# A change to a kernel

A Trainium2 kernel in Tile. Each change is traced through the code before it is run; then its result is given, and at the end why.

## The inputs

From the reference program:

~~~python
kernel_name = 'mk_adaln_d2_jaxref_r8_8990a8'
~~~

The reference program's inputs, by name, type and shape:

~~~text
L0_attn_hidden_states: float32 [4, 1024, 128]
L0_attn_Wq: float32 [128, 1024]
L0_attn_Wk: float32 [128, 256]
L0_attn_Wv: float32 [128, 256]
L0_attn_Wo: float32 [1024, 128]
L0_ffn_gate_w: float32 [8, 128]
L0_ffn_w1: float32 [8, 128, 352]
L0_ffn_w2: float32 [8, 176, 128]
L0_c: float32 [4, 128]
L0_wmod: float32 [128, 768]
L1_attn_W_in: float32 [128, 256]
L1_attn_conv_w: float32 [128, 1, 4]
L1_attn_conv_b: float32 [128]
L1_attn_W_xproj: float32 [128, 33]
L1_attn_log_A: float32 [128, 16]
L1_attn_D_param: float32 [128]
L1_attn_W_out: float32 [128, 128]
L1_ffn_router_w: float32 [128, 8]
L1_ffn_w1: float32 [8, 128, 512]
L1_ffn_w2: float32 [8, 512, 128]
L1_ffn_bias: float32 [1, 1, 128]
L1_c: float32 [4, 128]
L1_wmod: float32 [128, 768]
~~~

## The kernel

This version passes the check below. Parts that the changes do not touch are left out, as marked.

~~~python
import itertools
from contextlib import ExitStack, nullcontext
import numpy as np
import concourse.bass as bass
import concourse.tile as tile
from concourse import mybir
from concourse.masks import make_identity
from concourse._compat import with_exitstack
F32 = mybir.dt.float32
I32 = mybir.dt.int32
AF = mybir.ActivationFunctionType
ALU = mybir.AluOpType
AX = mybir.AxisListType
PSUM = bass.MemoryType.PSUM
P = 128
B, S, D = 4, 1024, 128
NT = B * S // P
TB = S // P
# ... lines 19 to 21 left out
QG = 32
LN_EPS = 1e-5
NE = 8
NST = 16
NCH = 16
NFC = 4
CAP = B * S // NE
NSLOT = NE * CAP
NB = 2 * S // P + NE - 1
# ... lines 31 to 34 left out
NL = TB // 2
NLB = 2 * NL + NE - 1
# ... lines 37 to 39 left out
def adaln_two_layers(ctx: ExitStack, tc: tile.TileContext, I: dict, out: bass.AP):
    nc = tc.nc
    cst = ctx.enter_context(tc.tile_pool(name="cst", bufs=1))
    sm = ctx.enter_context(tc.tile_pool(name="sm", bufs=2))
# ... lines 44 to 57 left out
    for j in range(0, P, QG):
        rows = causal[j : j + QG]
# ... lines 60 to 62 left out
    before = cst.tile([P, P], F32, name="before")
# ... lines 64 to 66 left out
    first = cst.tile([P, 1, NE], F32, name="first")
# ... lines 68 to 73 left out
    with tc.tile_pool(name="mw", bufs=1) as mw, tc.tile_pool(name="mps", bufs=2, space=PSUM) as mps:
        for l in range(2):
# ... lines 76 to 88 left out
            def rows(m, name):
# ... lines 90 to 95 left out
            for m in (2, 5):
                pr = rows(m, f"gp{l}{m}")
                raw = mw.tile([P, B, D], F32, tag="raw", bufs=2, name=f"raw{l}{m}")
                nc.vector.tensor_copy(raw, pr)
                size = mw.tile([P, B, D], F32, tag="size", bufs=2, name=f"size{l}{m}")
                nc.vector.scalar_tensor_tensor(size, raw, -1.0, raw, ALU.mult, ALU.max)
                nc.vector.tensor_scalar(size, size, 0.25, None, ALU.max)
                nc.vector.tensor_scalar(raw, raw, 0.0, 2.0, ALU.is_ge, ALU.mult)
                g = cst.tile([P, B, D], F32, name=f"gate{l}{m}")
                nc.vector.scalar_tensor_tensor(g, raw, -1.0, size, ALU.add, ALU.mult)
                gate.append(g)
    gate_a0, gate_b0, gate_a1, gate_b1 = gate
    def drained(steps):
        while True:
            try:
                next(steps)
            except StopIteration as end:
                return end.value
    def norm_steps(t0, nt, dst, on_act=True):
        mv = sm.tile([P, TB, 2], F32, tag="ln_mv", name="ln_mv")[:, :nt]
        for t in range(nt):
            st = sm.tile([P, 6], F32, tag="ln_st", bufs=4, name="ln_st")
            nc.vector.bn_stats(st, x[:, t0 + t, :])
            nc.vector.bn_aggr(mv[:, t, :], st)
            if t % 2 == 1:
                yield
        ve = sm.tile([P, TB], F32, tag="ln_ve", name="ln_ve")[:, :nt]
        nc.vector.tensor_scalar(ve, mv[:, :, 1], LN_EPS, None, ALU.add)
        r0 = sm.tile([P, TB], F32, tag="ln_r0", name="ln_r0")[:, :nt]
# ... lines 125 to 130 stand in the diff
        nc.vector.tensor_scalar(r1, r1, -0.5, 1.5, ALU.mult, ALU.add)
        nc.vector.tensor_mul(r1, r1, r0)
        if not on_act:
            for t in range(nt):
                nc.vector.tensor_scalar(
                    dst[:, t, :], x[:, t0 + t, :], mv[:, t, 0:1], r1[:, t : t + 1], ALU.subtract, ALU.mult
# ... lines 137 to 139 left out
        nc.vector.scalar_tensor_tensor(away, mv[:, :, 0], -1.0, r1, ALU.mult, ALU.mult)
        yield
        for t in range(nt):
            nc.scalar.activation(
                dst[:, t, :], x[:, t0 + t, :], AF.Identity, bias=away[:, t : t + 1], scale=r1[:, t : t + 1]
# ... lines 145 to 147 left out
    def feature_steps(src, dst, ps, scale, shift, on_act=True, tag="m"):
        for g in range(src.shape[1] // 4):
            tp = ps.tile([P, 512], F32, tag=tag, name="tp")
            for q in range(4):
                nc.tensor.transpose(tp[:, q * P : (q + 1) * P], src[:, 4 * g + q, :], ident)
            d = dst[:, g * 512 : (g + 1) * 512]
            if on_act:
                nc.scalar.activation(d, tp, AF.Identity, bias=shift, scale=scale)
            else:
                nc.vector.tensor_scalar(d, tp, scale, shift, ALU.mult, ALU.add)
            yield
    def add_gated(t, po, g, b):
        u = sm.tile([P, D], F32, tag="gated", bufs=3, name="gated")
# ... lines 161 to 168 left out
    def top2_steps(logits, pool):
        nt = logits.shape[1]
        wide = [P, nt, NE]
# ... lines 172 to 188 left out
        for r in range(2):
# ... lines 190 to 192 left out
            nc.vector.tensor_mul(key, key, first.to_broadcast(wide))
            nc.vector.tensor_reduce(km, key, AX.X, ALU.max)
            nc.vector.tensor_tensor(oh, key, over(km), ALU.is_equal)
            if r == 0:
                nc.vector.scalar_tensor_tensor(s, oh, -4.0, s, ALU.mult, ALU.add)
            found.append((mr, oh))
# ... lines 199 to 205 left out
    f_in = [nc.dram_tensor(f"blocks_in{b}", [NB * P, D], F32, kind="Internal").ap() for b in range(B)]
    f_out = [nc.dram_tensor(f"blocks_out{b}", [NB * P, D], F32, kind="Internal").ap() for b in range(B)]
    keep = ctx.enter_context(tc.tile_pool(name="keep", bufs=1))
# ... lines 209 to 211 left out
    with tc.tile_pool(name="cw", bufs=1) as cw:
        m_x = cw.tile([P, 1, D], F32, name="m_x")
        nc.scalar.dma_start(m_x[:, 0, :], I["m_in"][:, :D])
        nc.scalar.dma_start(conv_in.rearrange("p k d -> p (k d)"), I["m_cwT"].to_broadcast([P, 4 * D]))
        nc.vector.tensor_mul(conv_in, conv_in, m_x.to_broadcast([P, 4, D]))
    loads = []
    def load_block(pool, bufs, tag, table, expert, j):
        w = pool.tile([P, I[table].shape[2]], F32, tag=tag, bufs=bufs, name=tag)
        with tc.issue_after(loads[-1].ins) if loads else nullcontext():
# ... lines 221 to 237 stand in the diff
                    out=y,
                    out_offset=None,
# ... lines 240 to 250 stand in the diff
                ins,
                other.name,
                mybir.DependencyInfo(mybir.DependencyClass.Sync, mybir.DependencyReason.DATA),
                reason=reason,
            )
    def scatter(group, out, at, in_, fill):
        ins = nc.gpsimd.indirect_dma_start(
            out=out, out_offset=bass.IndirectOffsetOnAxis(ap=at, axis=0), in_=in_, in_offset=None
        ).ins
        if group:
            tc.declare_no_dep(ins, group=group[0], reason="different rows")
        else:
            group.append(f"rows of {ins.name}")
        tc.add_to_no_dep_group(group[0], ins)
        after_all(ins, fill, "zeros")
        group.append(ins)
    def behind(read, group):
        after_all(read.ins, group[1:], "scattered rows")
    kept, arrived, zeros = {}, {}, []
    hT0 = keep.tile([P, S + 3], F32, name="hT0")
    nc.gpsimd.memset(hT0[:, 0:3], 0.0)
    after = keep.tile([P, NE, TB], F32, tag="after", bufs=1, name="after")
    number = keep.tile([P, NB, NE], F32, tag="number", bufs=1, name="number")
    for n in range(TB):
# ... lines 275 to 283 stand in the diff
        blocks = pool.tile([P, NE], F32, tag="f_blocks", bufs=1, name="f_blocks")
        nc.vector.tensor_reduce(blocks, over, AX.X, ALU.add)
        upto = pool.tile([P, NE], F32, tag="f_upto", bufs=1, name="f_upto")
        nc.vector.tensor_tensor_scan(upto, ones[:, :NE], blocks, 0.0, ALU.mult, ALU.add)
        yield
        past = pool.tile([P, NB, NE], F32, tag="f_past", bufs=1, name="f_past")[:, :nb]
        nc.vector.tensor_tensor(past, number[:, :nb], upto.unsqueeze(1).to_broadcast([P, nb, NE]), ALU.is_ge)
        which = pool.tile([P, NB], F32, tag="f_which", bufs=1, name="f_which")[:, :nb]
        nc.vector.tensor_reduce(which, past, AX.X, ALU.add)
        return blocks, upto, which
    def sort_tokens(b, kept, pool, ps, tag, xtag="fxn", bank="m"):
        xn = pool.tile([P, TB, D], F32, tag=xtag, bufs=1, name="fxn")
        yield from norm_steps(b * TB, TB, xn)
        hT = pool.tile([P, S], F32, tag=tag, bufs=1, name="fhT")
        yield from feature_steps(xn, hT, ps, modT[0][:, 4, b : b + 1], modT[0][:, 3, b : b + 1], tag=bank)
        pl = ps.tile([P, TB, NE], F32, tag=bank, name="fpl")
# ... lines 300 to 306 left out
        pin = ps.tile([P, TB + 1, NE], F32, tag=bank, name="fpin")
# ... lines 308 to 316 left out
        nc.vector.scalar_tensor_tensor(z, m1, 1e-20, m2, ALU.add, ALU.add)
# ... lines 318 to 322 left out
        blocks, upto, which = yield from find_blocks(pin[:, TB, :], NB, sm)
        expert = keep.tile([P, NB], I32, tag=f"f_expert{b}", name="f_expert")
        nc.vector.tensor_scalar(expert, which, float(NE - 1), None, ALU.min)
        yield
        nc.vector.tensor_tensor(upto, upto, blocks, ALU.subtract)
        pos = sm.tile([P, TB, NE], F32, tag="f_pos", bufs=1, name="f_pos")
        nc.vector.scalar_tensor_tensor(
            pos, upto.unsqueeze(1).to_broadcast([P, TB, NE]), float(P), pin[:, :TB, :], ALU.mult, ALU.add
# ... lines 331 to 333 left out
        placei = keep.tile([P, 2, TB], I32, tag=f"f_placei{b}", name="f_placei")
        for k, oh in enumerate((oh1, oh2)):
            nc.vector.tensor_mul(oh, oh, pos)
            nc.vector.tensor_reduce(place[:, k], oh, AX.X, ALU.add)
            yield
        nc.vector.tensor_copy(placei, place)
        kept[b] = expert, placei, w
        arrived[b] = []
# ... lines 342 to 350 stand in the diff
            self.held = []
            self.load(0)
        def load(self, n):
            rows_in = f_in[self.b].rearrange("(q p) d -> p q d", p=P)
            m = min(3, NB - 3 * n)
            self.xe = self.pool.tile([P, 3, D], F32, tag="fxe", name="fxe")
            behind(nc.sync.dma_start(self.xe[:, :m], rows_in[:, 3 * n : 3 * n + m]), arrived[self.b])
        def turn(self, n):
            m = min(3, NB - 3 * n)
            tp = self.ps[0].tile([P, 3, P], F32, tag=self.ps[1], name="ftp")
            for r in range(m):
                nc.tensor.transpose(tp[:, r], self.xe[:, r], ident)
            self.xT = self.pool.tile([P, 3, P], F32, tag="fxT", bufs=1, name="fxT")
            shift, scale = modT[0][:, 3, self.b : self.b + 1], modT[0][:, 4, self.b : self.b + 1]
            nc.scalar.activation(self.xT[:, :m], tp[:, :m], AF.Identity, bias=shift, scale=scale)
# ... lines 366 to 373 stand in the diff
            for c in range(3):
# ... lines 375 to 395 stand in the diff
            if r == 2 or j + 1 == NB:
                rows_out = f_out[self.b].rearrange("(q p) d -> p q d", p=P)
                nc.sync.dma_start(rows_out[:, j - r : j + 1], self.ye[:, : r + 1])
    with ExitStack() as es:
        aw = es.enter_context(tc.tile_pool(name="aw", bufs=1))
        ab = es.enter_context(tc.tile_pool(name="ab", bufs=2))
        ps_sc = es.enter_context(tc.tile_pool(name="ps_sc", bufs=2, space=PSUM))
        ps_pt = es.enter_context(tc.tile_pool(name="ps_pt", bufs=2, space=PSUM))
        ps_po = es.enter_context(tc.tile_pool(name="ps_po", bufs=1, space=PSUM))
        ps_m = es.enter_context(tc.tile_pool(name="ps_m", bufs=1, space=PSUM))
# ... lines 406 to 415 left out
        for slots in f_in + xd + [g_in]:
            flat = slots.rearrange("(p r) d -> p (r d)", p=P)
            zeros.append([])
            for at in range(0, flat.shape[1], 512):
                n = min(512, flat.shape[1] - at)
                zeros[-1].append(nc.sync.dma_start(flat[:, at : at + n], mask[:, :n]).ins)
        def rotated(w, chunk, hT, dst):
# ... lines 423 to 426 left out
            for g in range(2):
                tok = slice(g * 512, (g + 1) * 512)
# ... lines 429 to 437 left out
        def features(b):
            xn = ab.tile([P, TB, D], F32, tag="xn", bufs=1, name="xn")
            drained(norm_steps(b * TB, TB, xn, on_act=False))
            hT = ab.tile([P, S], F32, tag="hT", bufs=1, name="hT")
            drained(feature_steps(xn, hT, ps_m, modT[0][:, 1, b : b + 1], modT[0][:, 0, b : b + 1], on_act=False))
            return hT
        def values(hT):
            v = ab.tile([P, TB, 4 * HD], F32, tag="v", bufs=1, name="v")
            for t in range(TB):
                pv = ps_m.tile([P, 4 * HD], F32, tag="m", name="pv")
                mm(nc, pv, hT[:, t * P : (t + 1) * P], wv)
                nc.scalar.copy(v[:, t, :], pv)
            return v
# ... lines 451 to 467 left out
        def probabilities(i, g, q, k, pr):
# ... lines 469 to 488 left out
            last = len(parts) - 1
# ... lines 490 to 534 left out
        rest = aw.tile([P, 2, P], F32, name="rest")
# ... lines 536 to 540 left out
        class Steps:
            def __init__(self, steps, n):
                self.steps, self.n = steps, n
            def take(self, n):
                for _ in range(min(n, self.n)):
                    next(self.steps)
                    self.n -= 1
        order = [7, 0, 6, 1, 5, 2, 4, 3]
        stages = [(b, c) for b in range(B) for c in range(2)]
        waiting = Steps(None, 0)
        blocks = None
        hT = features(0)
        made = []
        for _ in project(0, hT, made):
            pass
        for at, (b, c) in enumerate(stages):
# ... lines 557 to 560 left out
            sorting = sort_tokens(b - 1, kept, ab, ps_m, "xn") if c == 0 and b > 0 else iter(())
            back = first_returns(b - 2, ab, 2) if c == 1 and b > 1 else iter(())
            early = first_features() if (b, c) == stages[-1] else iter(())
            for n, i in enumerate(order):
                if n == 5 and at + 1 < len(stages):
                    if c == 1:
                        hT = features(b + 1)
                    made = []
# ... lines 569 to 571 left out
                pr = [
                    ab.tile([P, 4, keys], F32, tag=f"pr{hp}{int(long)}", bufs=1, name=f"pr{hp}") for hp in range(2)
# ... lines 574 to 576 left out
                for g in range(4):
                    if blocks is not None:
                        if g == 0:
                            blocks.turn(n)
                        else:
                            blocks.second(3 * n + g - 1)
                    probabilities(i, g, q, k, pr)
                    if blocks is not None and g < 3:
                        blocks.first(3 * n + g)
                    waiting.take(-(-waiting.n // (4 - g)))
                    if n > 5 and g % 2 == 1 or n == 7 and g == 0:
                        coming.take(1)
                    if n > 1:
                        next(sorting, None)
                        next(sorting, None)
                next(back, None)
                next(early, None)
                next(early, None)
                waiting = Steps(second_half(b, c, i, pr, v), i + 2)
            drained(sorting)
            drained(back)
            drained(early)
            blocks = None
            if c == 0 and b > 0:
                blocks = Blocks(b - 1, ab, (ps_m, "m"), [(ps_m, "m")], rest)
        waiting.take(TB + 1)
    w1l = ctx.enter_context(tc.tile_pool(name="w1l", bufs=1))
    m_gate = w1l.tile([P, D], F32, name="m_gate")
    nc.sync.dma_start(m_gate, I["m_in"][:, D:])
    m_B = load(w1l, "m_B")
    m_C = load(w1l, "m_C")
    m_dt = load(w1l, "m_dt")
# ... lines 609 to 613 left out
    nc.sync.dma_start(biasr[:, 0, :], I["g_bias"].to_broadcast([P, D]))
    gate_bias = w1l.tile([P, B, D], F32, name="gate_bias")
    nc.gpsimd.tensor_mul(gate_bias, gate_b1, biasr.to_broadcast([P, B, D]))
    outv = out.rearrange("(t p) d -> p t d", p=P)
    slot = w1l.tile([P, 2, NT], I32, name="slot")
    wgt = w1l.tile([P, 2, NT], F32, name="wgt")
    with ExitStack() as es:
        mc = es.enter_context(tc.tile_pool(name="mc", bufs=1))
        db = es.enter_context(tc.tile_pool(name="db", bufs=2))
        mb_scope = es.enter_context(ExitStack())
        mb = mb_scope.enter_context(tc.tile_pool(name="mb", bufs=2))
        fw_scope = ExitStack()
        fb = fw_scope.enter_context(tc.tile_pool(name="fb", bufs=2, side="right"))
        ps_u = es.enter_context(tc.tile_pool(name="ps_u", bufs=1, space=PSUM))
        ps_y = es.enter_context(tc.tile_pool(name="ps_y", bufs=1, space=PSUM))
        ps_g = es.enter_context(tc.tile_pool(name="ps_g", bufs=1, space=PSUM))
        ps_m = es.enter_context(tc.tile_pool(name="ps_m", bufs=1, space=PSUM))
        wrow = mc.tile([P, 2 * D], F32, name="wrow")
        nc.sync.dma_start(wrow, I["wmod1"][:, 3 * D : 5 * D])
        row = {}
        def shift_and_scale():
            for m, what in ((3, "shift"), (4, "scale")):
                pr = ps_m.tile([P, B, D], F32, tag="m", name=f"rp{m}")
                for b in range(B):
                    scb = mc.tile([P, P], F32, tag="scb", bufs=2, name="scb")
                    nc.gpsimd.tensor_copy(scb, silu_c[1][:, b : b + 1].to_broadcast([P, P]))
                    mm(nc, pr[:, b, :], scb, wrow[:, (m - 3) * D : (m - 2) * D])
                r = mc.tile([P, B, D], F32, name=f"row_{what}")
                nc.scalar.activation(r, pr, AF.Copy, bias=1.0 if m == 4 else 0.0)
                row[what] = r
                yield
# ... lines 645 to 659 stand in the diff
        spread = mc.tile([P, NCH, 8, NST], F32, name="spread")
        nc.gpsimd.tensor_copy(
            spread.rearrange("p c a n -> p (c a) n"), ident.unsqueeze(2).to_broadcast([P, P, NST])
        )
        group = mc.tile([P, 8], F32, name="group")
        nc.vector.tensor_reduce(group, ident.rearrange("p (a n) -> p a n", n=NST), AX.X, ALU.add)
# ... lines 666 to 670 left out
        nc.vector.tensor_scalar(skip, ident, m_D, None, ALU.mult)
        count = mc.tile([P, 1, 2, NE], F32, name="count")
        nc.gpsimd.memset(count, 0.0)
        def wide(tag, bufs=2, cols=S):
            return mb.tile([P, cols], F32, tag=tag, name=tag, bufs=bufs)
        def halves():
            return [slice(g * 512, (g + 1) * 512) for g in range(2)]
        def softplus_steps(r):
            ex = mb.tile([P, TB], F32, tag="sp_e", name="sp_e")
            nc.vector.scalar_tensor_tensor(ex, r, -1.0, r, ALU.mult, ALU.min)
# ... lines 681 to 683 left out
            nc.vector.tensor_scalar(w, ex, 2.0, None, ALU.add)
# ... lines 685 to 690 left out
            for k in range(7, 0, -1):
                nc.vector.scalar_tensor_tensor(s, s, 1.0 / (2 * k + 1), w2, ALU.add, ALU.mult)
                if k == 4:
                    yield
            nc.vector.scalar_tensor_tensor(s, s, 1.0, w, ALU.add, ALU.mult)
            nc.vector.tensor_scalar(r, r, 0.0, None, ALU.max)
            dl = mb.tile([P, TB], F32, tag="sp_d", name="sp_d")
            nc.vector.scalar_tensor_tensor(dl, s, 2.0, r, ALU.mult, ALU.add)
            return dl
        def scan_inputs(b):
            if b == 0:
                hT = hT0
            else:
                xn = mb.tile([P, TB, D], F32, tag="xn", bufs=1, name="xn")
                yield from norm_steps(b * TB, TB, xn)
                hT = wide("hT", 1, S + 3)
                nc.gpsimd.memset(hT[:, 0:3], 0.0)
                yield from feature_steps(xn, hT[:, 3:], ps_m, modT[1][:, 1, b : b + 1], modT[1][:, 0, b : b + 1])
            xc = wide("xc")
            sz = wide("sz")
            for tok in halves():
                p1 = ps_m.tile([P, 512], F32, tag="m", name="p1")
                for k in range(4):
                    mm(nc, p1, conv_in[:, k, :], hT[:, tok.start + k : tok.stop + k], start=(k == 0), stop=(k == 3))
                nc.scalar.activation(xc[:, tok], p1, AF.Silu, bias=m_cb)
                p2 = ps_m.tile([P, 512], F32, tag="m", name="p2")
                mm(nc, p2, m_gate, hT[:, tok.start + 3 : tok.stop + 3])
                nc.scalar.activation(sz[:, tok], p2, AF.Silu)
                yield
# ... lines 720 to 725 stand in the diff
            dl = yield from softplus_steps(r)
            dt = wide("dt")
            dg = mb.tile([P, TB, P], F32, tag="xn", bufs=1, name="dg")
            nc.vector.tensor_mul(
# ... lines 730 to 732 left out
            for g in range(2):
                p1 = ps_m.tile([P, 512], F32, tag="m", name="p1")
                mm(nc, p1, ones, dg[:, 4 * g : 4 * g + 4, :].rearrange("p t q -> p (t q)"))
                nc.scalar.copy(dt[:, g * 512 : (g + 1) * 512], p1)
            du = wide("du")
            nc.gpsimd.tensor_mul(du, dt, xc)
            yield
            bc = []
            for name, wt in (("bb", m_B), ("cc", m_C)):
                v = wide(name)
                for tok in halves():
                    p1 = ps_m.tile([P, 512], F32, tag="m", name="p1")
                    mm(nc, p1, wt, xc[:, tok])
                    nc.scalar.copy(v[:, tok], p1)
                bc.append(v)
# ... lines 748 to 758 stand in the diff
                nc.vector.tensor_mul(pu, pu, bb[:, tok])
                da = wide("da", 3, 512)
                nc.scalar.activation(da, dt[:, tok], AF.Exp, scale=negA[:, c : c + 1])
                h = wide("h", 3, 512)
# ... lines 763 to 771 stand in the diff
                next_to(n == 3, lambda: mm(nc, to, gather[:, v, :], hc, start=False, stop=(v == 3)))
        def scan_output(b, g, py, sz):
            y = wide("yh", 1, 512)
            nc.vector.tensor_mul(y, py, sz[:, g * 512 : (g + 1) * 512])
# ... lines 776 to 785 stand in the diff
            yield from norm_steps(tiles.start, nt, hx)
            hT2 = db.tile([P, S], F32, tag="hT2", bufs=1, name="hT2")[:, : nt * P]
            yield from feature_steps(hx, hT2, ps_m, modT[1][:, 4, b : b + 1], modT[1][:, 3, b : b + 1], tag="d")
            hs = db.tile([P, TB, D], F32, tag="hs", bufs=1, name="hs")[:, :nt]
            nc.gpsimd.tensor_mul(hs, hx, row["scale"][:, b : b + 1, :].to_broadcast([P, nt, D]))
            nc.gpsimd.tensor_add(hs, hs, row["shift"][:, b : b + 1, :].to_broadcast([P, nt, D]))
            pl = ps_m.tile([P, nt, NE], F32, tag="d", name="pl")
            for t in range(nt):
                mm(nc, pl[:, t, :], hT2[:, t * P : (t + 1) * P], g_rw)
            yield
            m1, m2, oh1, oh2 = yield from top2_steps(pl, db)
            full = [P, nt, 2, NE]
            oh = db.tile([P, TB, 2, NE], F32, tag="oh", name="oh")[:, :nt]
# ... lines 799 to 801 left out
            pin = ps_m.tile(full, F32, tag="d", name="pin")
            pinf = pin.rearrange("p t k e -> p (t k e)")
            mm(nc, pinf, before, ohf, stop=False)
            for n in range(1, nt):
                at = n * 2 * NE
                mm(nc, pinf[:, at:], ones, ohf[:, : nt * 2 * NE - at], start=False, stop=(n == nt - 1))
            mine = db.tile([P, 1, 2, NE], F32, tag="mine", name="mine")
            nc.vector.tensor_reduce(mine[:, 0], oh.rearrange("p t k e -> p k e t"), AX.X, ALU.add)
            pall = ps_m.tile([P, 1, 2, NE], F32, tag="d", name="pall")
# ... lines 811 to 851 left out
        def dispatch_last():
            b, t0, nt, nb = B - 1, NT - NL, NL, NLB
            hx = db.tile([P, TB, D], F32, tag="hx", bufs=1, name="hx")[:, :nt]
            yield from norm_steps(t0, nt, hx)
            hT2 = db.tile([P, S], F32, tag="hT2", bufs=1, name="hT2")[:, : nt * P]
# ... lines 857 to 869 left out
            last = nt * 2 * NE
            mm(nc, pinf[:, :last], before, ohf, stop=False)
            for n in range(1, nt):
                at = n * 2 * NE
# ... lines 874 to 884 left out
            weight = db.tile([P, 2, nt], F32, tag="wgt", bufs=1, name="wgt")
# ... lines 886 to 893 left out
            blocks, upto, which = yield from find_blocks(total, nb, db)
            expert = db.tile([P, nb], I32, tag="g_expert", bufs=1, name="g_expert")
# ... lines 896 to 906 left out
            placei = db.tile([P, 2, nt], I32, tag="g_placei", bufs=1, name="g_placei")
# ... lines 908 to 919 left out
        def last_experts():
            b, nb = B - 1, NLB
            expert = sent[0][0]
            rows_in = g_in.rearrange("(q p) d -> p q d", p=P)
            rows_out = g_out.rearrange("(q p) d -> p q d", p=P)
            ws, ins, xT, ye = {}, {}, {}, {}
# ... lines 926 to 928 left out
            def rows(q):
# ... lines 930 to 932 left out
            def hidden(j):
                q = j - j % 4
                if j == q:
                    n = min(4, nb - q)
                    tp = ps_m.tile([P, 4, P], F32, tag="m", name="gtp")
                    for r in range(n):
                        nc.tensor.transpose(tp[:, r], ins[q][:, r], ident)
                    xT[q] = eb.tile([P, 4, P], F32, tag="gxT", name="gxT")
                    shift, scale = modT[1][:, 3, b : b + 1], modT[1][:, 4, b : b + 1]
                    nc.vector.tensor_scalar(xT[q][:, :n], tp[:, :n], scale, shift, ALU.mult, ALU.add)
                    if q + 4 < nb:
                        rows(q + 4)
                    ye[q] = eb.tile([P, 4, D], F32, tag="gye", name="gye")
                n = min(2, nb - j)
                ph = [ps_u.tile([P, NFC, P], F32, tag=f"pu{(j + r) % 4}", name="gph") for r in range(n)]
                act = eb.tile([P, 2, NFC, P], F32, tag="gact", name="gact")
                for r in range(n):
                    for f in range(NFC):
                        mm(nc, ph[r][:, f], ws[j + r][:, f * P : (f + 1) * P], xT[q][:, j - q + r])
                    nc.scalar.activation(act[:, r], ph[r], AF.Gelu_apprx_tanh)
                return j, n, act
            def results(j, n, act):
                q = j - j % 4
                py = ps_y.tile([P, 2, D], F32, tag="py", name="gpy")
                for r in range(n):
                    w = ws.pop(j + r)
                    for f in range(NFC):
                        w2 = w[:, NFC * P + f * D : NFC * P + (f + 1) * D]
                        mm(nc, py[:, r], act[:, r, f], w2, start=(f == 0), stop=(f == NFC - 1))
                nc.vector.tensor_mul(
                    ye[q][:, j - q : j - q + n], py[:, :n], gate_b1[:, b : b + 1, :].to_broadcast([P, n, D])
# ... lines 964 to 966 left out
                if j > q or j + n == nb:
                    nc.scalar.dma_start(rows_out[:, q : j + n], ye[q][:, : j + n - q])
            rows(0)
            for j in range(0, 6, 2):
                load(j)
            made = None
            for j in range(0, nb, 2):
                ahead = hidden(j)
                if made is not None:
                    results(*made)
                made = ahead
# ... lines 978 to 985 stand in the diff
                        return
                    try:
                        next(self.steps)
                    except StopIteration as end:
                        self.value, self.ended = end.value, True
            def rest(self):
# ... lines 992 to 1062 stand in the diff
        banks = itertools.cycle([(ps_u, "pu0"), (ps_u, "pu1"), (ps_u, "pu2"), (ps_u, "pu3")])
        outs = itertools.cycle([(ps_y, "py"), (ps_g, "g")])
        def expert(k, e):
            at = slice(e * CAP, (e + 1) * CAP)
            xe = eb.tile([P, NS, D], F32, tag="xe", bufs=4, name="xe")
            load_xe = nc.sync.dma_start(xe, xd[k][at, :].rearrange("(q p) d -> p q d", p=P))
            if (k, e) == (1, NE - 1):
                loads.append(load_xe)
            tp = ps_m.tile([P, CAP], F32, tag="m", name="xtp")
            for q in range(NS):
                nc.tensor.transpose(tp[:, q * P : (q + 1) * P], xe[:, q, :], ident)
            xT = eb.tile([P, CAP], F32, tag="xT", name="xT")
            nc.vector.tensor_copy(xT, tp)
            act = eb.tile([P, NFC, CAP], F32, tag="act", name="act")
            for f in range(NFC):
                pool, tag = next(banks)
                ph = pool.tile([P, CAP], F32, tag=tag, name="ph")
                mm(nc, ph, g_w[:, e, f * P : (f + 1) * P], xT)
                nc.scalar.activation(act[:, f, :], ph, AF.Gelu_apprx_tanh)
            return e, k, act
        def expert_out(e, k, act):
            at = slice(e * CAP, (e + 1) * CAP)
            pool, tag = next(outs)
            py = pool.tile([P, NS, D], F32, tag=tag, name="ypy")
            for q in range(NS):
                for f in range(NFC):
                    w = g_w[:, e, NFC * P + f * D : NFC * P + (f + 1) * D]
                    mm(nc, py[:, q, :], act[:, f, q * P : (q + 1) * P], w, start=(f == 0), stop=(f == NFC - 1))
# ... lines 1091 to 1097 stand in the diff
                    out=y,
                    out_offset=None,
                    in_=yd[k][:, :],
                    in_offset=bass.IndirectOffsetOnAxis(ap=slot[:, k, t : t + 1], axis=0),
# ... lines 1102 to 1109 stand in the diff
                nc.sync.dma_start(outv[:, 4 * g : 4 * g + 4, :], x[:, 4 * g : 4 * g + 4, :])
        def slots_steps():
            waiting = None
            for k in range(2):
                for e in range(NE):
                    made = expert(k, e)
                    yield
# ... lines 1117 to 1136 stand in the diff
def _arrays(i):
    f32 = np.float32
    wq = i["L0_attn_Wq"].reshape(D, 2, 2, 4, 32, 2).transpose(0, 1, 3, 2, 5, 4).reshape(D, 1024)
    wk = i["L0_attn_Wk"].reshape(D, 2, 2, 32, 2).transpose(0, 1, 2, 4, 3).reshape(D, 256)
    wo = i["L0_attn_Wo"].reshape(2, 2, 4, HD, D).transpose(1, 3, 0, 2, 4).reshape(P, 8, D)
# ... lines 1142 to 1148 left out
    fw = np.zeros((NE, P, FW), f32)
# ... lines 1150 to 1156 left out
    a = {
        "x": i["L0_attn_hidden_states"].reshape(B * S, D),
# ... lines 1159 to 1186 left out
def kernel(**inputs):
# ... lines 1188 to 1191 left out
    I = {
        k: nc.dram_tensor(f"in_{k}", v.shape, mybir.dt.from_np(v.dtype), kind="ExternalInput").ap()
# ... lines 1194 to 1200 left out
~~~

## The check

Each version is built for the chip and then run in the instruction-level simulator with its race detector on. The run must end, and the outputs must be finite and agree with the reference within bounds. A version can fail by a data race, a semaphore race, a deadlock, NaN or inf, wrong values, a read of memory that it has not written, or a refusal by the build. The simulator fills memory that was never written with NaN and refuses most reads of bytes that still belong to an earlier tile. Tile gives a tile its slot at its first write; tiles of one tag take their slots in the order in which the code first writes them, while other ready work may be reordered; a deadlock over slots is found when the kernel is built.

## Change 1, to the kernel above

~~~diff
--- before.py
+++ after.py
@@ -125,6 +125,7 @@
         nc.scalar.activation(r0, ve, AF.Ln)
         nc.scalar.activation(r0, r0, AF.Exp, scale=-0.5)
         yield
+        yield
         r1 = sm.tile([P, TB], F32, tag="ln_r1", name="ln_r1")[:, :nt]
         nc.vector.tensor_mul(r1, r0, r0)
         nc.vector.tensor_mul(r1, r1, ve)
@@ -221,17 +222,20 @@
             e = nc.sync.value_load(expert[0:1, j : j + 1], min_val=0, max_val=NE - 1)
             loads.append(nc.sync.dma_start(w.unsqueeze(1), I[table][bass.ds(e, 1)].rearrange("e p c -> p e c")))
         return w
-    def return_steps(src, t0, nt, placei, w, pool, bufs, store=False):
+    def return_steps(src, t0, nt, placei, w, pool, bufs, store=False, lag=1):
         came = []
         def add():
-            for t, k, y in came:
+            here = came.pop(0)
+            for t, k, y in here:
                 xt = x[:, t0 + t, :]
                 nc.vector.scalar_tensor_tensor(xt, y, w[:, k, t : t + 1], xt, ALU.mult, ALU.add)
-            if store and came and came[0][0] % 2 == 1:
-                at = t0 + came[0][0] - 1
+            if store and here[0][0] % 2 == 1:
+                at = t0 + here[0][0] - 1
                 nc.sync.dma_start(outv[:, at : at + 2, :], x[:, at : at + 2, :])
         for t in range(nt):
-            here = []
+            if len(came) == lag:
+                add()
+            came.append([])
             for k in range(2):
                 y = pool.tile([P, D], F32, tag="fy", bufs=bufs, name="fy")
                 nc.gpsimd.indirect_dma_start(
@@ -240,11 +244,11 @@
                     in_=src[:, :],
                     in_offset=bass.IndirectOffsetOnAxis(ap=placei[:, k, t : t + 1], axis=0),
                 )
-                here.append((t, k, y))
+                came[-1].append((t, k, y))
+            yield
+        while came:
             add()
-            came = here
-            yield
-        add()
+            yield
     def after_all(ins, others, reason):
         for other in others:
             tc.add_manual_dep(
@@ -275,9 +279,9 @@
         nc.gpsimd.memset(after[:, :, n : n + 1], float(P * n))
     for n in range(NB):
         nc.gpsimd.memset(number[:, n : n + 1, :], float(n))
-    def first_returns(b, pool, bufs):
+    def first_returns(b, pool, bufs, lag=1):
         _, placei, w = kept[b]
-        return return_steps(f_out[b], b * TB, TB, placei, w, pool, bufs)
+        return return_steps(f_out[b], b * TB, TB, placei, w, pool, bufs, lag=lag)
     def find_blocks(total, nb, pool):
         over = pool.tile([P, NE, TB], F32, tag="f_over", bufs=1, name="f_over")
         nc.vector.tensor_tensor(over, total.unsqueeze(2).to_broadcast([P, NE, TB]), after, ALU.is_gt)
@@ -342,9 +346,10 @@
         for t in range(TB):
             for k in range(2):
                 scatter(arrived[b], f_in[b][:, :], placei[:, k, t : t + 1], xn[:, t, :], zeros[b])
-                yield
+            yield
     class Blocks:
-        def __init__(self, b, pool, ps, banks, rest):
+        def __init__(self, b, pool, ps, banks, rest, outs=1):
+            self.outs = outs
             self.b, self.expert, self.pool, self.ps, self.rest = b, kept[b][0], pool, ps, rest
             self.banks = itertools.cycle(banks)
             self.ws = [load_block(pool, 3, "fw", "f_w", self.expert, j) for j in range(3)]
@@ -366,8 +371,10 @@
             if 3 * n + 3 < NB:
                 self.load(n + 1)
         def first(self, j):
-            if j >= NB:
-                return
+            if j < NB:
+                self.hidden(j)
+                self.gated(j)
+        def hidden(self, j):
             w, r = self.ws[len(self.held)], j % 3
             bank, tag = next(self.banks)
             pf = bank.tile([P, 4, P], F32, tag=tag, name="pf")
@@ -375,21 +382,29 @@
                 mm(nc, pf[:, c], w[:, c * P : (c + 1) * P], self.xT[:, r])
             sg = self.pool.tile([P, 2, P], F32, tag="fsg", name="fsg")
             nc.scalar.activation(sg, pf[:, 0:2], AF.Tanh, scale=0.5)
+            self.held.append([pf, sg])
+        def gated(self, j):
+            pf, sg = self.held[-1]
             nc.vector.scalar_tensor_tensor(sg, sg, 1.0, pf[:, 0:2], ALU.add, ALU.mult)
             am = self.pool.tile([P, P], F32, tag="fam", name="fam")
             ar = self.rest[:, j % 2]
             nc.vector.scalar_tensor_tensor(am, sg[:, 0], 0.5, pf[:, 2], ALU.mult, ALU.mult)
             nc.vector.scalar_tensor_tensor(ar[:NR], sg[:NR, 1], 0.5, pf[RU : RU + NR, 1], ALU.mult, ALU.mult)
-            self.held.append((pf, am, ar))
+            self.held[-1] = (pf, am, ar)
         def second(self, j):
-            if j >= NB:
-                return
-            w, r = self.ws.pop(0), j % 3
+            if j < NB:
+                self.product(j)
+                self.result(j)
+        def product(self, j):
+            w = self.ws.pop(0)
             pf, am, ar = self.held.pop(0)
-            if r == 0:
-                self.ye = self.pool.tile([P, 3, D], F32, tag="fye", bufs=1, name="fye")
             mm(nc, pf[:, 3], ar, w[:, 4 * P : 5 * P], stop=False)
             mm(nc, pf[:, 3], am, w[:, 3 * P : 4 * P], start=False)
+            self.made = pf
+        def result(self, j):
+            r, pf = j % 3, self.made
+            if r == 0:
+                self.ye = self.pool.tile([P, 3, D], F32, tag="fye", bufs=self.outs, name="fye")
             nc.vector.tensor_mul(self.ye[:, r], pf[:, 3], gate_b0[:, self.b, :])
             if j + 3 < NB:
                 self.ws.append(load_block(self.pool, 3, "fw", "f_w", self.expert, j + 3))
@@ -645,15 +660,21 @@
         rest = fb.tile([P, 2, P], F32, tag="rest", bufs=1, name="rest")
         nc.gpsimd.memset(rest, 0.0)
         def first_blocks(b):
-            blocks = Blocks(b, fb, (ps_g, "g"), [(ps_g, "g"), (ps_m, "d")], rest)
+            blocks = Blocks(b, fb, (ps_g, "g"), [(ps_g, "g"), (ps_u, "pu3")], rest, 2)
+            blocks.turn(0)
+            blocks.hidden(0)
+            yield
             for j in range(NB):
-                if j % 3 == 0:
-                    blocks.turn(j // 3)
-                blocks.first(j)
+                blocks.gated(j)
                 if j > 0:
-                    blocks.second(j - 1)
+                    blocks.result(j - 1)
+                blocks.product(j)
+                if j + 1 < NB:
+                    if (j + 1) % 3 == 0:
+                        blocks.turn((j + 1) // 3)
+                    blocks.hidden(j + 1)
                 yield
-            blocks.second(NB - 1)
+            blocks.result(NB - 1)
         negA = mc.tile([P, NCH], F32, name="negA")
         nc.scalar.activation(negA, m_logA, AF.Exp)
         nc.vector.tensor_scalar(negA, negA, -1.0, None, ALU.mult)
@@ -720,6 +741,7 @@
             pd = ps_m.tile([P, TB], F32, tag="m", name="pd")
             for t in range(TB):
                 mm(nc, pd[:, t : t + 1], xc[:, t * P : (t + 1) * P], m_dt)
+            yield
             r = mb.tile([P, TB], F32, tag="sp_r", name="sp_r")
             nc.vector.tensor_copy(r, pd)
             yield
@@ -748,11 +770,11 @@
                 yield
             return sz, xc, dt, du, *bc
         turn = itertools.count()
-        def scan(pair, g, carry, dt, du, bb, cc):
+        def scan(pair, banks, g, carry, dt, du, bb, cc):
             tok = slice(g * 512, (g + 1) * 512)
-            hcs, pus = [], []
+            pus = []
             for c in pair:
-                pu = ps_u.tile([P, 512], F32, tag=f"pu{next(turn) % 4}", name="pu")
+                pu = ps_u.tile([P, 512], F32, tag=f"pu{next(turn) % banks}", name="pu")
                 mm(nc, pu, spread[:, c].rearrange("p a n -> p (a n)"), du[:, tok])
                 pus.append(pu)
             for c, pu in zip(pair, pus):
@@ -763,9 +785,9 @@
                 nc.vector.tensor_tensor_scan(h, da, pu, carry[:, c : c + 1] if g else 0.0, ALU.mult, ALU.add)
                 if g == 0:
                     nc.scalar.copy(carry[:, c : c + 1], h[:, 511:512])
-                hcs.append(wide("hc", 10, 512))
-                nc.gpsimd.tensor_mul(hcs[-1], h, cc[:, tok])
-            return hcs
+                hc = wide("hc", 10, 512)
+                nc.gpsimd.tensor_mul(hc, h, cc[:, tok])
+                yield hc
         def collected(v, hcs, py):
             for n, hc in reversed(list(enumerate(hcs))):
                 to = py[32 * n : 32 * n + 32, :]
@@ -776,10 +798,12 @@
             pw = ps_m.tile([P, 4, D], F32, tag="d", name="pw")
             for q in range(4):
                 mm(nc, pw[:, q], y[:, q * P : (q + 1) * P], m_out)
+            yield
             u = mb.tile([P, 4, D], F32, tag="wide_gated", bufs=1, name="wide_gated")
             nc.vector.tensor_mul(u, pw, gate_a1[:, b : b + 1, :].to_broadcast([P, 4, D]))
             xt = x[:, b * TB + 4 * g : b * TB + 4 * g + 4, :]
             nc.gpsimd.tensor_add(xt, xt, u)
+            yield
         def dispatch(b, t0, nt):
             hx = db.tile([P, TB, D], F32, tag="hx", bufs=1, name="hx")[:, :nt]
             tiles = slice(b * TB + t0, b * TB + t0 + nt)
@@ -978,8 +1002,8 @@
                 yield
             results(*made)
         class Beside:
-            def __init__(self, steps, at, n):
-                self.steps, self.at, self.n, self.value, self.ended = steps, at, n, None, False
+            def __init__(self, steps, n=1):
+                self.steps, self.n, self.value, self.ended = steps, n, None, False
             def take(self, n):
                 for _ in range(n):
                     if self.ended:
@@ -992,71 +1016,74 @@
                 while not self.ended:
                     self.take(1)
                 return self.value
-        inputs = Beside(scan_inputs(0), 0, 1)
-        sending = None
-        output = None
+        ordered = es.enter_context(ExitStack())
+        ordered.enter_context(tc.manual_schedule(engines={mybir.EngineType.DVE}))
+        inputs = {0: Beside(scan_inputs(0))}
+        returns = {B - 2: Beside(first_returns(B - 2, db, 6, 2))}
+        sorting = Beside(sort_tokens(B - 1, kept, db, ps_g, "hT2", "hx", "g"))
+        blocks = None
+        while not inputs[0].ended:
+            for f in (inputs[0], returns[B - 2], sorting):
+                f.take(1)
+        rows = Beside(shift_and_scale())
+        sends, last, giving = [], None, None
         for b in range(B):
-            sz, xc, *scanned = inputs.rest()
+            sz, xc, *scanned = inputs.pop(b).rest()
             carry = mb.tile([P, NCH], F32, tag="carry", name="carry")
-            beside, among = [], []
-            if b == 0:
-                beside.append(Beside(first_returns(B - 2, db, 6), 4, 1))
-                beside.append(Beside(sort_tokens(B - 1, kept, db, ps_m, "hT2", "hx", "d"), 1, 4))
-                beside.append(Beside(shift_and_scale(), NCH - 3, 1))
-            if b == 1:
-                among.append(Beside(first_blocks(B - 1), 1, 1))
-            if b == 2:
-                beside.append(Beside(first_returns(B - 1, db, 6), 0, 2))
-            if sending is not None:
-                beside.append(sending)
-            if b + 1 < B:
-                inputs = Beside(scan_inputs(b + 1), 5 if b == 2 else 1, 3)
-                beside.append(inputs)
-            hcs, late = [], None
+            hcs = []
             for m in range(NCH):
                 g, n = divmod(m, NCH // 2)
-                hcs += scan([4 * (2 * n % 4 + r) + n // 2 for r in range(2)], g, carry, *scanned)
-                for f in among:
-                    if m >= f.at:
-                        f.take(1)
-                if n == 1:
-                    if late is not None:
-                        late()
-                        late = None
-                        if b + 1 == B:
-                            beside.append(Beside(dispatch(b, 0, TB - NL), m + 1, 8))
-                    elif output is not None:
-                        output()
-                        output = None
+                pair = [4 * (2 * n % 4 + r) + n // 2 for r in range(2)]
+                free = 4 if blocks is None or blocks.ended else 3
+                for r, hc in enumerate(scan(pair, free, g, carry, *scanned)):
+                    hcs.append(hc)
+                    if n == 2 and last is not None:
+                        if r == 0:
+                            giving = scan_output(*last)
+                        next(giving)
+                        if r == 1:
+                            if (b, g) == (B - 1, 1):
+                                sends.append(Beside(dispatch(b, 0, TB - NL), 2))
+                            elif g == 0:
+                                sends.append(Beside(dispatch(b - 1, 0, TB), 1 + b // (B - 1)))
+                            last = None
+                    before_it = returns.get(b + 1)
+                    if b + 1 < B and b + 1 not in inputs and (b == 0 or before_it is not None and before_it.ended):
+                        inputs[b + 1] = Beside(scan_inputs(b + 1))
+                    for f in list(inputs.values()) + list(returns.values()) + [sorting] + sends[:1]:
+                        f.take(f.n)
+                    if sends and sends[0].ended:
+                        sends.pop(0)
+                    if b == 0 and m >= NCH - 3:
+                        rows.take(1)
+                    if blocks is None and sorting.ended:
+                        blocks = Beside(first_blocks(B - 1))
+                    elif blocks is not None:
+                        blocks.take(1)
+                        if blocks.ended and B - 1 not in returns:
+                            returns[B - 1] = Beside(first_returns(B - 1, db, 6, 2))
+                            fw_scope.close()
+                            gw = ctx.enter_context(tc.tile_pool(name="gw", bufs=1, side="right"))
+                            g_w = gw.tile([P, NE, NFC * (P + D)], F32, name="g_w")
+                            for e in range(NE):
+                                nc.sync.dma_start(g_w[:, e, :], I["g_w"][e])
+                if n == 1 and last is not None:
+                    collected(3, *last_hcs)
                 if n == 2:
                     py = ps_y.tile([P, 512], F32, tag="py", name="py")
                     mm(nc, py, skip, xc[:, g * 512 : (g + 1) * 512], stop=False)
                 if n % 2 == 1 and n > 1:
-                    collected(n // 2 - 1, hcs[:4], py)
-                    hcs = hcs[4:]
-                if n == NCH // 2 - 1:
-                    def late(b=b, g=g, hcs=hcs, py=py, sz=sz):
-                        collected(3, hcs, py)
-                        scan_output(b, g, py, sz)
-                    hcs = []
-                for f in beside:
-                    if m >= f.at:
-                        f.take(f.n)
-                for f in among:
-                    if m >= f.at:
-                        f.take(1)
-            output = late
-            for f in beside + among:
-                f.rest()
-            if b + 1 < B:
-                sending = Beside(dispatch(b, 0, TB), 2, 3)
-            if b == 1:
-                fw_scope.close()
-                gw = ctx.enter_context(tc.tile_pool(name="gw", bufs=1, side="right"))
-                g_w = gw.tile([P, NE, NFC * (P + D)], F32, name="g_w")
-                for e in range(NE):
-                    nc.sync.dma_start(g_w[:, e, :], I["g_w"][e])
-        output()
+                    if n == NCH // 2 - 1:
+                        collected(2, hcs[:4], py)
+                        last, last_hcs, hcs = (b, g, py, sz), (hcs[4:], py), []
+                    else:
+                        collected(n // 2 - 1, hcs[:4], py)
+                        hcs = hcs[4:]
+        for f in sends:
+            f.rest()
+        collected(3, *last_hcs)
+        drained(scan_output(*last))
+        ordered.close()
         mb_scope.close()
         eb = es.enter_context(tc.tile_pool(name="eb", bufs=2))
         NS = CAP // P
@@ -1091,7 +1118,9 @@
             ye = eb.tile([P, NS, D], F32, tag="ye", name="ye")
             nc.vector.tensor_copy(ye, py)
             nc.scalar.dma_start(yd[k][at, :].rearrange("(q p) d -> p q d", p=P), ye)
-        def collect(k, g):
+        came = []
+        def fetch(k, g):
+            here = []
             for t in range(4 * g, 4 * g + 4):
                 y = eb.tile([P, D], F32, tag="y", bufs=8, name="y")
                 nc.gpsimd.indirect_dma_start(
@@ -1102,8 +1131,17 @@
                     bounds_check=NSLOT - 1,
                     oob_is_err=False,
                 )
-                nc.vector.scalar_tensor_tensor(
-                    y, y, wgt[:, k, t : t + 1], gate_b1[:, t // TB, :], ALU.mult, ALU.mult
+                here.append((t, y))
+            came.append((k, g, here))
+        def add_oldest():
+            if not came:
+                return
+            k, g, here = came.pop(0)
+            for t, y in here:
+                tc.keep_in_program_order(
+                    nc.vector.scalar_tensor_tensor(
+                        y, y, wgt[:, k, t : t + 1], gate_b1[:, t // TB, :], ALU.mult, ALU.mult
+                    )
                 )
                 nc.vector.tensor_add(x[:, t, :], x[:, t, :], y)
             if k == 1:
@@ -1117,20 +1155,24 @@
                     if waiting is not None:
                         expert_out(*waiting)
                     waiting = made
-                    if k == 1 and 4 * e < NT - NL:
-                        collect(0, e)
+                    if k == 1 and e > 0:
+                        add_oldest()
+                        fetch(0, e - 1)
                     yield
             expert_out(*waiting)
-        slots = Beside(slots_steps(), 0, 1)
-        sending = Beside(dispatch_last(), 0, 2)
+        slots = Beside(slots_steps())
+        sending = Beside(dispatch_last(), 2)
         while not sending.ended:
             slots.take(1)
             sending.take(sending.n)
         slots.rest()
-        blocks = Beside(last_experts(), 0, 1)
+        blocks = Beside(last_experts())
+        blocks.take(1)
         for g in range((NT - NL) // 4):
+            add_oldest()
+            fetch(1, g)
             blocks.take(1)
-            collect(1, g)
+        add_oldest()
         blocks.rest()
         _, placei, w = sent[0]
         drained(return_steps(g_out, NT - NL, NL, placei, w, db, 6, store=True))
~~~

### Trace

1. The hunks, in order.
- `norm_steps`: one more `yield` after `r0`.
- `return_steps`, `first_returns`: a `lag`; tag `fy`.
- `sort_tokens`: one `yield` per `t`.
- `Blocks`: split into `hidden`, `gated`, `product`, `result`; `fye` gets `bufs=self.outs`.
- `first_blocks`: banks `g` and `pu3` in place of `g` and `d`; new order.
- `scan_inputs`: a `yield` between `pd` and its copy, tag `m`.
- `scan`: a generator; `pu` tag modulo `banks`.
- `scan_output`: yields around `pw` (tag `d`) and the update of `x`.
- `Beside` loses `at`.
- Main loop: `tc.manual_schedule` on DVE; `sort_tokens` on `ps_g`, tag `g`; new start conditions; `g_w` load moved.
- `collect` split into `fetch` and `add_oldest`, tag `y`; tail loop reordered.

2. `fy` slots. With `lag=2`, t=0 and t=1 hold four tiles. At t=2 `add()` for t=0 is traced before two more, so six slots suffice. With `lag=1`, `add()` for t-1 precedes the gathers of t; `bufs=2` closes. `while came` drains the rest, and `store` fires at odd t as before. A run has 8 + 2 = 10 yields and ends on take 11.

3. Yield counts. `norm_steps` at nt=8: four in the statistics loop, two after `r0`, one after `away`, so 7, plus any in lines 145 to 147, which are left out. `feature_steps` gives 2. `scan_inputs(0)`: 2 + 1 + 1 + 1 (`k == 4`) + 1 + 2 = 8, plus any in lines 681 to 690 and 730 to 732, ending at take 9 or later. `scan_inputs(b>0)`: at least 17 yields. `sort_tokens`: 7 + 2 + 1 + 1 + 2 + 8 = 21 printed, plus those of `top2_steps` and any in the other lines left out. In attention it gets 6·4·2 = 48 takes and then `drained(sorting)`.

4. Timeline. Each b has 16 values of m with 2 `hc` each, so 32 steps. The prologue takes at least 9 of each generator. `returns[2]` ends by about step 2 of b=0. Sorting ends between about step 13 and step 28 of b=0. `NB` = 16 + 7 = 23, so `first_blocks` has 24 yields and ends on take 25: overall step 38 to 53, inside b=1. `returns[3]` ends 11 steps later, step 49 to 64. `inputs[2]` starts at step 0 of b=1, since `returns[2]` has ended. `inputs[3]` starts in b=2 once `returns[3].ended`, before `inputs.pop(3)`.

5. Is `x` read before its update? `scan_inputs(b + 1)` norms `x` of b+1 and is gated by `before_it.ended` for b+1 = 2, 3. For b=1 the returns ran in attention at stage (3, 1). `dispatch(b - 1, 0, TB)` is appended at n=2, r=1, after the second `next(giving)`, which traces `tensor_add(xt, xt, u)`. The g=0 half was given at m=10. At b=0, g=0 `last` is None. `last` is set at every n=7 and used at the next n=1 and n=2, and the final one is given after the loop.

6. `py` and `hc`. `collected(3, *last_hcs)` at n=1 closes the old `py`. Its reader `tensor_mul(y, py, ...)` is traced at n=2, r=0, ahead of the new `py` written after the inner loop. `hc` holds 4 old tiles plus 4 new by n=1, so 8. At n=3 it holds 8 before `collected(0)`, again 8 at n=5 and n=7. Ten slots cover this. `v` runs 0, 1, 2, 3 over the same groups as before.

7. Bank `d`. `scan_output` writes `pw` at r=0 and reads it at r=1. Does a `dispatch` write a `d` tile in between? That needs `sends[:1]` live at n=2, r=0. `dispatch(0)` is appended at step 5 of b=1 with n=1, and is taken from step 5. The next `pw` comes at m=10, step 20, after 15 takes. Its printed yields are 7 + 2 + 1 = 10 up to `pl`, then those of `top2_steps`, then lines 811 to 851, which are left out. So it is probably still live at step 20.

8. Two cases follow, with `ps_m` at `bufs=1`. First: `pl` is still to be read when `pw` is written. `pw` waits for the reads of `pl`, which DVE meets in later takes; the reader of `pw` at step 21 sits before them in DVE order if those reads run past step 20. Second: `pin` is written in the take of step 20 and its DVE reader is traced before `tensor_mul(u, pw, ...)`, which closes a cycle if DVE keeps trace order. On the printed count, takes 11 to 16 fall inside `top2_steps` or just after it. With five or more yields there, `pin` comes at take 16 or later. Lines 145 to 147, 172 to 188, 199 to 205 and 811 to 851 bear on this and are left out. The suspicion stays open.

9. Bank `g` in `first_blocks`. `pf` of even j uses `g`, of odd j `pu3`. `turn` writes `tp` in `g`. At j=2 the order is `gated(2)`, `result(1)`, `product(2)`, `turn(1)`, `hidden(3)`, yield, `gated(3)`, `result(2)`. `tp` needs the slot of `pf` for j=2, which is released only by `result(2)` on DVE. In trace order `result(2)` stands behind `gated(3)`. `gated(3)` needs `sg` from `hidden(3)`, which needs `xT` from the activation of `tp`. So `tp` waits on `result(2)`, which waits behind `gated(3)`, which waits on `tp`.

10. The same check at j=0 and j=1. `hidden(1)` writes `pu3` after `product(0)`, no clash. At j=1: `gated(1)`, `result(0)`, `product(1)`, then `hidden(2)` takes `g`, already released by `result(0)`. At j=5, `turn(2)` follows `result(4)`, so `g` is free, and `hidden(6)` follows the read of `tp`. The cycle of step 9 arises at j=2, 8, 14 and 20. The passing code traced `turn(1)` before `second(2)` too, but DVE work could be reordered there. Now the generator runs inside `tc.manual_schedule(engines={DVE})`, since `ordered.close()` comes after the loop. With DVE pinned to the traced order, nothing lifts `result(2)` over `gated(3)`.

11. `pu3` at the start of the blocks. `free` is fixed per m. If `blocks` is created at r=0, its first take at r=1 comes after both `pu` reads are traced. While `banks` is 3, consecutive `turn` values give distinct banks. The switch of modulus happens between pairs, whose readers are already traced.

12. Remaining places. `pd` on `m` across its yield: `rows` also uses `m` at b=0, m≥13, step 26 on, while `inputs[1]` reaches `pd` near take 12 on the printed count. `row` is filled by step 27, before `dispatch(0)`. Tail: `fetch(0, e - 1)` covers g=0 to 6, as did `4 * e < 28`. The first `add_oldest()` of the last loop adds (0, 6), and the last adds (1, 6). At most 8 `y` tiles are live. `fye` grows by 1536 bytes a partition.

13. Weighing. Data flow and slot counts close in steps 2 to 6, 11 and 12. Step 8 is a possible cycle on `d` that rests on unprinted lines. Steps 9 and 10 give a cycle on bank `g` from printed lines, met first at j=2 of `first_blocks`, provided the manual schedule holds DVE to program order as its use implies. The forecast is a deadlock over the `g` slot, found at build.

Verdict before the run: it deadlocks (chance of passing: 14 in 100).

### Result

The version deadlocked.

~~~text
DeadlockException: Deadlock detected!
Tile hT_15846 (needed by I-15847, InstMemset from kernel.py::728) is waiting for a slot of tag 'hT' (without tag= or offset=, a tile's tag is its name) of pool 'mb' (bufs=1); all of that tag's slots are held by hT_14992.
Tile fxe_14391 (needed by I-14392, InstDMACopy from kernel.py::362) is waiting for a slot of tag 'fxe' (without tag= or offset=, a tile's tag is its name) of pool 'fb' (bufs=2); all of that tag's slots are held by fxe_14148, fxe_14265.
Tile ftp_14259 (needed by I-14260, InstMatmult from kernel.py::367) is waiting for a slot of tag 'g' of pool 'ps_g' (bufs=1); all of that tag's slots are held by pf_14209.
Tile fw_14341 (needed by I-14351, InstDMACopy from kernel.py::223) is waiting for a slot of tag 'fw' (without tag= or offset=, a tile's tag is its name) of pool 'fb' (bufs=3); all of that tag's slots are held by fw_14196, fw_14246, fw_14300.
Tile da_14436 (needed by I-14437, InstActivation from kernel.py::783) is waiting for a slot of tag 'da' (without tag= or offset=, a tile's tag is its name) of pool 'mb' (bufs=3); all of that tag's slots are held by da_14329, da_14361, da_14404.
Tile pu_14401 (needed by I-14402, InstMatmult from kernel.py::38) is waiting for a slot of tag 'pu1' of pool 'ps_u' (bufs=1); all of that tag's slots are held by pu_14324.
Tile pu_14472 (needed by I-14473, InstMatmult from kernel.py::38) is waiting for a slot of tag 'pu2' of pool 'ps_u' (bufs=1); all of that tag's slots are held by pu_14326.
Tile pu_14474 (needed by I-14475, InstMatmult from kernel.py::38) is waiting for a slot of tag 'pu0' of pool 'ps_u' (bufs=1); all of that tag's slots are held by pu_14399.
Tile py_14749 (needed by I-14750, InstMatmult from kernel.py::38) is waiting for a slot of tag 'py' (without tag= or offset=, a tile's tag is its name) of pool 'ps_y' (bufs=1); all of that tag's slots are held by py_14080.
[cut]
~~~

## Trying a fix

Step 9 of the trace found it. In the message `ftp_14259` is `tp` of `turn(1)`, and `pf_14209`, which holds `g`, is the tile of j=2. The `fw` line fits: the three tiles held are the weights of blocks 3, 4 and 5, and `fw_14341` is that of block 6. `result(2)` must precede `gated(3)`.

~~~diff
--- before.py
+++ after.py
@@ -667,9 +667,10 @@
             for j in range(NB):
                 blocks.gated(j)
-                if j > 0:
+                if j % 3 > 0:
                     blocks.result(j - 1)
                 blocks.product(j)
                 if j + 1 < NB:
                     if (j + 1) % 3 == 0:
+                        blocks.result(j)
                         blocks.turn((j + 1) // 3)
                     blocks.hidden(j + 1)
~~~

Before each `turn` after the first, `result(j)` now directly follows `product(j)`, so `g` is free without `gated(j + 1)`. The skipped call at j % 3 == 0 keeps one result per block; block 22 still gets its own after the loop. Slot counts, space and the 24 yields stay the same. The risk left is the `d` bank of step 8, where `pw` is held across a yield beside a `dispatch`; it rests on left-out lines. Chance of passing: 68 in 100.

The patched version passed the check.

The run confirms that tracing `result(j)` ahead of `turn` cures the deadlock, and that the `d` risk did not occur; the patched version was not run on a chip. "`result(2)` must precede `gated(3)`" is too strong: at j = 2, 8, 14 and 20 a `tp` in `pu3`, whose last tile `result(j - 1)` has already read, should also break the cycle, and `tp` must stay in `g` at the other turns, where `pu3` holds the unread tile. At j = 5, 11 and 17 `g` is free, so the patch over-orders there. It gives up the deferral of `result(j)` at seven turns.

## Why change 1 failed

The rule: a one-slot tag is released by its holder's last reader, as the code and the message show, and under `tc.manual_schedule` DVE keeps the traced order. That second half is read from its use here, and the runs bear it out: tracing the reader earlier was enough. The earlier kernel also traced `turn(1)` before `second(2)`, protected because no manual schedule pinned DVE.

On a chip. The build stops while the instructions are being ordered, so no program exists and nothing reaches a chip.

The trace in hindsight. Steps 9 and 10 decided it; j = 2, 8, 14, 20 recounts, and the result bears out the guess about `manual_schedule`.

Step 4 puts the end of `returns[2]` late: with nine takes in the prologue, take 11 falls on step 1, counting from 0 as step 7 counts, and any further yields of `scan_inputs(0)` in left-out lines put it earlier still. Nothing in the forecast rests on it.

Steps 3, 4, 7 and 8 rested on left-out lines; the upper bound 28 was a guess. The cycle on `d` in step 8 did not occur in the patched version, which leaves `scan_output` and `dispatch` untouched.

To carry over. When an engine is pinned to traced order and a software pipeline is reordered, check each new tile that must wait for a held slot, in PSUM or SBUF. Where the use that frees the slot runs on that engine, or waits for work on it, that engine's part must be traced ahead of every instruction on the engine that depends on the new tile.
